# Start-up schedule of the attention phase: clearing of the score pads, order of the first key transposes and modulation sums, and the bound that selects the FFN weight path

A Trainium2 kernel in raw Bass, reviewed for correctness before it was run.

## The reference

~~~python
import numpy as np
import jax
import jax.numpy as jnp
def _softmax(x, axis=-1):
    return jax.nn.softmax(x, axis=axis)
def _gelu(x):
    return jax.nn.gelu(x, approximate=True)
def _silu(x):
    return jax.nn.silu(x)
def _sigmoid(x):
    return jax.nn.sigmoid(x)
def _layernorm(x, axis=-1, eps=1e-05):
    m = jnp.mean(x, axis=axis, keepdims=True)
    v = jnp.var(x, axis=axis, keepdims=True)
    return (x - m) / jnp.sqrt(v + eps)
def _scatter_add(tgt, idx, src, axis=0):
    return tgt.at[idx].add(src)
def _segment_sum(src, seg, n):
    return jax.ops.segment_sum(src, seg, n)
kernel_name = 'mk_adaln_d1_jaxref_r2_1b9895'
def setup_inputs(seed: int=0):
    np.random.seed(seed)
    _w = jnp.asarray
    def _L0_attn_setup():
        import jax, jax.numpy as jnp
        import numpy as np
        B, T, C, H = (2, 512, 512, 16)
        D = C // H
        EPS = 1e-06
        key = jax.random.key(seed)
        k1, k2, k3, k4, k5 = jax.random.split(key, 5)
        s = 0.02
        return {'x': jax.random.normal(k1, (B, T, C), dtype=jnp.float32), 'w_qkv': jax.random.normal(k2, (3 * C, C), dtype=jnp.float32) * s, 'b_qkv': jax.random.normal(k3, (3 * C,), dtype=jnp.float32) * s, 'w_out': jax.random.normal(k4, (C, C), dtype=jnp.float32) * s, 'b_out': jax.random.normal(k5, (C,), dtype=jnp.float32) * s}
    _L0_attn_in = _L0_attn_setup()
    def _L0_ffn_setup():
        import jax, jax.numpy as jnp
        import numpy as np
        DIM = 512
        HIDDEN = 1536
        SCALE = 1.0 / 127.0
        def _dequant(w_int, dtype):
            return w_int.astype(dtype) * jnp.asarray(SCALE, dtype)
        key = jax.random.key(seed)
        k_x, k_g, k_u, k_d = jax.random.split(key, 4)
        x = jax.random.normal(k_x, (4, 1024, DIM), dtype=jnp.float32)
        w_gate = jax.random.randint(k_g, (HIDDEN, DIM), -127, 128, dtype=jnp.int32)
        w_up = jax.random.randint(k_u, (HIDDEN, DIM), -127, 128, dtype=jnp.int32)
        w_down = jax.random.randint(k_d, (DIM, HIDDEN), -127, 128, dtype=jnp.int32)
        return {'x': x, 'w_gate': w_gate, 'w_up': w_up, 'w_down': w_down}
    _L0_ffn_in = _L0_ffn_setup()
    _L0_c = _w((lambda *s: np.random.randn(*s).astype(np.float32) * 0.05)(1, 512))
    _L0_wmod = _w((lambda *s: np.random.randn(*s).astype(np.float32) * 0.05)(512, 6 * 512) * 512 ** (-0.5))
    _d = {'L0_attn_x': _L0_attn_in['x'], 'L0_attn_w_qkv': _L0_attn_in['w_qkv'], 'L0_attn_b_qkv': _L0_attn_in['b_qkv'], 'L0_attn_w_out': _L0_attn_in['w_out'], 'L0_attn_b_out': _L0_attn_in['b_out'], 'L0_ffn_w_gate': _L0_ffn_in['w_gate'], 'L0_ffn_w_up': _L0_ffn_in['w_up'], 'L0_ffn_w_down': _L0_ffn_in['w_down'], 'L0_c': _L0_c, 'L0_wmod': _L0_wmod}
    _x0 = _d['L0_attn_x']
    _d['L0_attn_x'] = jax.random.normal(jax.random.fold_in(jax.random.key(seed), 1), (1, 8192, 512), dtype=_x0.dtype)
    del _x0
    return _d
def reference(L0_attn_x, L0_attn_w_qkv, L0_attn_b_qkv, L0_attn_w_out, L0_attn_b_out, L0_ffn_w_gate, L0_ffn_w_up, L0_ffn_w_down, L0_c, L0_wmod):
    def _L0_attn_ref(x, w_qkv, b_qkv, w_out, b_out):
        import jax, jax.numpy as jnp
        import numpy as np
        B, T, C, H = (2, 512, 512, 16)
        D = C // H
        EPS = 1e-06
        b, t, c = x.shape
        qkv = x @ w_qkv.T + b_qkv
        q, k, v = jnp.split(qkv, 3, axis=-1)
        def to_heads(u):
            return u.reshape(b, t, H, D).transpose(0, 2, 1, 3).astype(jnp.float32)
        q, k, v = (to_heads(q), to_heads(k), to_heads(v))
        q_prime = jax.nn.elu(q) + 1.0
        k_prime = jax.nn.elu(k) + 1.0
        kv_cumsum = jnp.cumsum(jnp.einsum('bhtd,bhte->bhtde', k_prime, v), axis=2)
        context = jnp.einsum('bhtd,bhtde->bhte', q_prime, kv_cumsum)
        norm = jnp.einsum('bhtd,bhtd->bht', q_prime, jnp.cumsum(k_prime, axis=2))
        out = context / (norm[..., None] + EPS)
        out = out.astype(x.dtype).transpose(0, 2, 1, 3).reshape(b, t, c)
        return out @ w_out.T + b_out
    def _L0_ffn_ref(x, w_gate, w_up, w_down):
        import jax, jax.numpy as jnp
        import numpy as np
        DIM = 512
        HIDDEN = 1536
        SCALE = 1.0 / 127.0
        def _dequant(w_int, dtype):
            return w_int.astype(dtype) * jnp.asarray(SCALE, dtype)
        wg = _dequant(w_gate, x.dtype)
        wu = _dequant(w_up, x.dtype)
        wd = _dequant(w_down, x.dtype)
        gate = jnp.einsum('bsd,hd->bsh', x, wg)
        up = jnp.einsum('bsd,hd->bsh', x, wu)
        h = jax.nn.silu(gate) * up
        return jnp.einsum('bsh,dh->bsd', h, wd)
    x = L0_attn_x
    mod = (_silu(L0_c) @ L0_wmod).reshape(L0_c.shape[0], 6, 1, -1)
    sa, ca, ga, sb, cb, gb = (mod[:, 0], mod[:, 1], mod[:, 2], mod[:, 3], mod[:, 4], mod[:, 5])
    ga = (2 * (ga >= 0) - 1) * jnp.maximum(jnp.abs(ga), 0.25)
    gb = (2 * (gb >= 0) - 1) * jnp.maximum(jnp.abs(gb), 0.25)
    h = _layernorm(x, axis=-1) * (1 + ca) + sa
    x = x + ga * _L0_attn_ref(h, L0_attn_w_qkv, L0_attn_b_qkv, L0_attn_w_out, L0_attn_b_out)
    h = _layernorm(x, axis=-1) * (1 + cb) + sb
    x = x + gb * _L0_ffn_ref(h, L0_ffn_w_gate, L0_ffn_w_up, L0_ffn_w_down)
    return x
_drawn_inputs = setup_inputs
def setup_inputs(seed=0):
    import zlib
    import numpy as np
    out = dict(_drawn_inputs(seed))
    spreads = {}
    factors = {'L0_attn_w_qkv': 8.0, 'L0_attn_b_qkv': 8.0, 'L0_attn_w_out': 8.0, 'L0_attn_b_out': 8.0}
    for name, (base, spread) in spreads.items():
        noise = np.random.default_rng([zlib.crc32(name.encode()), seed]).standard_normal(out[name].shape)
        drawn = base * np.exp(spread * noise) if base else spread * noise
        out[name] = jnp.asarray(drawn.astype(out[name].dtype))
    for name, factor in factors.items():
        out[name] = (out[name] * factor).astype(out[name].dtype)
    return out
~~~

## The kernel before

This version passed the check below.

Parts that the change does not touch are left out, as marked.

~~~python
from contextlib import ExitStack
import concourse.bass as bass
from concourse import mybir
F32 = mybir.dt.float32
F32R = mybir.dt.float32r
I32 = mybir.dt.int32
ALU = mybir.AluOpType
ACT = mybir.ActivationFunctionType
P = 128
HD = 32
HG = P // HD
HV = HD + 1
LN_EPS = 1e-5
ATTN_EPS = 1e-6
W_SCALE = 1.0 / 127.0
W_HELD = 100.0
AX = mybir.AxisListType.X
def adaln_block(nc, x, wqkv_t, b_qk, b_v, wout_t, b_out, w_ffn, c_in, wmod_t, out):
    T, C = x.shape
    F = w_ffn.shape[0] // 3 // C
    wg_t, wu_t = (w_ffn[i * C * F:(i + 1) * C * F].rearrange("(k p n) -> p k n", p=P, n=F) for i in (0, 1))
    wd_t = w_ffn[2 * C * F:3 * C * F].rearrange("(k p n) -> p k n", p=P, n=C)
    KC = C // P
    KF = F // P
    H = C // HD
    GV = HG * HV
    CH = P
    TB = 2 * CH
    NB = T // TB
    NT = 4
    FB = NT * P
    NF = T // FB
    assert NB % 2 == 0 and NB >= 6 and NF % 2 == 0 and KC == 4 and KF % 2 == 0
    MID = 1
    SCORE_ORDER = (2, 3, 0, 1)
    TURN_AT = KF - 4
    turn_bank = (6, 7, 4, 5)
    NP = 3 * C * F // (NB * P)
    w_pieces = w_ffn.rearrange("(n p c) -> n p c", p=P, c=NP)
    x_blocks = x.rearrange("(n t p) c -> n p t c", p=P, t=2)
    x_chunks = x.rearrange("(n p) c -> n p c", p=P)
    x1_dram = nc.dram_tensor("x1_dram", (T, C), F32, kind="Internal").ap()
    x1_chunks = x1_dram.rearrange("(n p) c -> n p c", p=P)
    x1_blocks = x1_dram.rearrange("(n t p) c -> n p t c", p=P, t=NT)
    gates_dram = nc.dram_tensor("gates_dram", (2, C), F32, kind="Internal").ap()
    out_blocks = out.rearrange("(n t p) c -> n p t c", p=P, t=NT)
    with ExitStack() as ctx:
        def sem(name):
            return ctx.enter_context(nc.semaphore(name))
        base = (nc.sbuf_base + 63) // 64 * 64
        top = [base]
        def at(name, shape, dtype, offset):
            return nc.alloc_sbuf_tensor_at(name, shape, dtype, offset=offset)
        def sb(name, shape, dtype):
            n = 4
            for s in shape[1:]:
                n *= s
            t = at(name, shape, dtype, top[0])
            top[0] += (n + 31) // 32 * 32
            return t
        ident = sb("ident", (P, P), F32)
        mod_cols = sb("mod_cols", (P, 4 * KC), F32)
        gb_rows = sb("gb_rows", (P, C), F32)
        neg_half = sb("neg_half", (P, NT), F32)
# ... lines 65 to 81 left out
        stage_m = sb("stage_m", (P, 2, KC, C), F32)
        stage_m2 = at("stage_m2", (P, 3, KC, C), F32, stage_at)
        wg = at("wg", (P, KC, F), F32R, stage_at)
        wg_full = at("wg_full", (P, KC, F), F32, stage_at)
        qpad_h = at("qpad_h", (P, KC, HG, CH), F32R, stage_at + KC * F * 4)
        qpad_l = at("qpad_l", (P, KC, HG, CH), F32R, stage_at + (KC * F + KC * HG * CH) * 4)
        assert KC * F == KC * 3 * C and HG * CH == C
        phase1_at = top[0]
# ... lines 90 to 119 left out
        gab_rows = sb("gab_rows", (P, C), F32)
        gates = sb("gates", (P, 4, KC), F32)
        ones_row = sb("ones_row", (P, P), F32)
        piece_at = top[0]
# ... lines 124 to 149 left out
        bank = [ctx.enter_context(nc.psum_tensor(f"bank{b}", (P, 512), F32)) for b in range(8)]
# ... lines 151 to 153 left out
        c_loaded = sem("c_loaded")
        bias_cols_loaded = sem("bias_cols_loaded")
        bias_rows_loaded = sem("bias_rows_loaded")
        silu_ready = sem("silu_ready")
        wmod_loaded = [sem(f"wmod_loaded{s}") for s in range(6)]
        cols_ready = sem("cols_ready")
        wqkv_loaded = [sem(f"wqkv_loaded{k}") for k in range(KC)]
        wqkv_h_ready = sem("wqkv_h_ready")
        wqkv_ready = sem("wqkv_ready")
        wqkv_mid_ready = sem("wqkv_mid_ready")
        wmod_scaled = sem("wmod_scaled")
        wmod_summed = sem("wmod_summed")
        neg_ready = sem("neg_ready")
        gab_ready = sem("gab_ready")
        gates_ready = sem("gates_ready")
        gates_stored = sem("gates_stored")
        gates_loaded = sem("gates_loaded")
        wout_loaded = sem("wout_loaded")
        wout_scaled = sem("wout_scaled")
        wout_h_ready = sem("wout_h_ready")
        wout_ready = sem("wout_ready")
        state_zeroed = sem("state_zeroed")
        setup_step = sem("setup_step")
        wg_loaded = sem("wg_loaded")
        wu_loaded = sem("wu_loaded")
        wd_loaded = sem("wd_loaded")
        x_loaded = [sem("x_loaded0"), sem("x_loaded1")]
        bn_done = sem("bn_done")
        stats_ready = sem("stats_ready")
        var_ready = sem("var_ready")
        rstd_ready = sem("rstd_ready")
        xn_ready = sem("xn_ready")
        x_turned = sem("x_turned")
        hf_ready = sem("hf_ready")
        hh_ready = sem("hh_ready")
        hl_ready = sem("hl_ready")
        qk_done = sem("qk_done")
        qk_read = sem("qk_read")
        elu_parts = sem("elu_parts")
        qk_ready = sem("qk_ready")
        k_turned = sem("k_turned")
        k_rows_ready = sem("k_rows_ready")
        v_done = sem("v_done")
        v_ready = sem("v_ready")
        pads_cleared = sem("pads_cleared")
        pad_h_ready = sem("pad_h_ready")
        pad_l_ready = sem("pad_l_ready")
        scores_done = sem("scores_done")
        masked_ready = sem("masked_ready")
        context_done = sem("context_done")
        den_ready = sem("den_ready")
        rden_ready = sem("rden_ready")
        ctx_ready = sem("ctx_ready")
        state_done = sem("state_done")
        state_ready = sem("state_ready")
        ctx_turned = sem("ctx_turned")
        ctx_h_ready = sem("ctx_h_ready")
        ctx_l_ready = sem("ctx_l_ready")
        out_done = sem("out_done")
        xres_loaded = [sem("xres_loaded0"), sem("xres_loaded1")]
        xres_ready = sem("xres_ready")
        x1_ready = sem("x1_ready")
        x1_stored = [sem("x1_stored0"), sem("x1_stored1")]
        piece_loaded = sem("piece_loaded")
        piece_read = sem("piece_read")
        ends_ready = sem("ends_ready")
        bounds_ready = sem("bounds_ready")
        held_ready = sem("held_ready")
        count_done = sem("count_done")
        count_ready = sem("count_ready")
        full_loaded = sem("full_loaded")
        x1_loaded = [sem("x1_loaded0"), sem("x1_loaded1")]
        f_bn = sem("f_bn")
        f_stats = sem("f_stats")
        f_var = sem("f_var")
        f_rstd = sem("f_rstd")
        f_norm = sem("f_norm")
        f_turned = sem("f_turned")
        f_mod = sem("f_mod")
        f_h = sem("f_h")
        f_l = sem("f_l")
        gu_done = sem("gu_done")
        sil_ready = sem("sil_ready")
        hid_ready = sem("hid_ready")
        hid_h_ready = sem("hid_h_ready")
        hid_l_ready = sem("hid_l_ready")
        down_k = sem("down_k")
        scaled = sem("scaled")
        y_ready = sem("y_ready")
# ... lines 243 to 259 left out
        def _(sp):
# ... lines 261 to 263 left out
            BY_TILE, BY_ROW = "(k p) c -> p k c", "(p k) c -> p k c"
# ... lines 265 to 272 left out
            sp.dma_start(xb[:, 1], x_blocks[1]).then_inc(x_loaded[1], 16)
            sp.wait_ge(cols_ready, 1)
            load_wmod(2, stage_m[:, 0], BY_ROW)
            sp.dma_start(bv_rows[:], b_v.partition_broadcast(P)).then_inc(bias_rows_loaded, 16)
            sp.dma_start(gab_rows[:], b_out.partition_broadcast(P)).then_inc(bias_rows_loaded, 16)
            sp.wait_ge(wqkv_ready, KC - 1)
            sp.wait_ge(wqkv_mid_ready, 1)
            sp.dma_start(stage_m2[:, 2], wout_t.rearrange("(k p) n -> p k n", p=P)).then_inc(wout_loaded, 16)
            for s in (3, 4):
                load_wmod(s, stage_m2[:, s - 3], BY_TILE)
            def spread_gate(i, rows):
                sp.wait_ge(gates_ready, i + 1)
                sp.dma_start(gates_dram[i].rearrange("(p k) -> p k", p=P), gates[:, i]).then_inc(gates_stored, 16)
                sp.wait_ge(gates_stored, 16 * (i + 1))
                sp.dma_start(rows, gates_dram[i].partition_broadcast(P)).then_inc(gates_loaded, 16)
            spread_gate(0, ga_rows)
            sp.wait_ge(wout_ready, 1)
            load_wmod(5, stage_m2[:, 2], BY_ROW)
            def store_x1(chunk, c):
                sp.wait_ge(x1_ready, chunk + 1)
# ... lines 293 to 328 left out
                fstep(2 * j + 2, j + 1, 0, False, True)
                fstep_load(2 * j + 2, 0)
            fstep(NF - 3, None, 1, False, True)
            fstep_load(NF - 3, 1)
            fstep(NF - 2, None, 0, False, True)
            fstep(NF - 1, None, 1, False, False)
            sp.wait_ge(y_stored, 16 * NF)
        @block.gpsimd
        def _(pool):
            pool.memset(ident[:], 0.0)
            pool.memset(causal[:], 1.0)
            pool.memset(neg_half[:], -0.5)
            pool.memset(eps_cols[:], LN_EPS)
            pool.memset(ones_row[:], 1.0)
            pool.memset(v_rows[:], 1.0)
            pool.memset(masked[:, 0], 0.0).then_inc(consts_ready, 1)
            pool.wait_ge(consts_ready, 1)
            pool.affine_select(out=ident[:], in_=ident[:], compare_op=ALU.not_equal, fill=1.0, base=0,
                               pattern=[[-1, P]], channel_multiplier=1)
            pool.affine_select(out=causal[:], in_=causal[:], compare_op=ALU.is_ge, fill=0.0, base=0,
                               pattern=[[1, CH]], channel_multiplier=-1).then_inc(consts_ready, 1)
            def rstd_of(m):
                pool.wait_ge(stats_ready, 2 * m + 2)
                pool.tensor_tensor(var_eps[:, 0:2], mean_var[:, 0:2, 1], eps_cols[:, 0:2], ALU.add).then_inc(var_ready, 1)
                pool.wait_ge(var_ready, m + 1)
                pool.tensor_tensor(rstd[:, 0:2], var_eps[:, 0:2], neg_half[:, 0:2], ALU.pow).then_inc(rstd_ready, 1)
            def f_rstd_of(b):
                pool.wait_ge(f_stats, NT * b + NT)
                pool.tensor_tensor(var_eps[:], mean_var[:, :, 1], eps_cols[:], ALU.add).then_inc(f_var, 1)
                pool.wait_ge(f_var, b + 1)
                pool.tensor_tensor(rstd[:], var_eps[:], neg_half[:], ALU.pow).then_inc(f_rstd, 1)
            def residual(chunk, loads, c):
                pool.wait_ge(xres_loaded[c], 16 * loads)
                if isinstance(chunk, int) and chunk == 0:
                    pool.wait_ge(gab_ready, 1)
                pool.tensor_tensor(xres[:, c], xres[:, c], gab_rows[:], ALU.add).then_inc(xres_ready, 1)
            def scale_wmod(s):
                pool.wait_ge(wmod_loaded[s], 16)
                pool.tensor_tensor(stage_m2[:, s - 3], stage_m2[:, s - 3],
                                   silu_rows[:].unsqueeze(1).broadcast_to((P, KC, C)), ALU.mult).then_inc(wmod_scaled, 1)
            rstd_of(0)
            pool.wait_ge(wqkv_h_ready, MID + 1)
            pool.tensor_tensor(wqkv_l[:, MID], stage_w[:, MID], wqkv_h[:, MID].bitcast(F32), ALU.subtract)\
                .then_inc(wqkv_mid_ready, 1)
            rstd_of(1)
            pool.wait_ge(silu_ready, 1)
            scale_wmod(3)
            scale_wmod(4)
            def step(i, half, parity, first, has_x, has_proj):
                if not has_proj:
                    pool.wait_ge(v_done, 2 * NB)
                    pool.dma_start(wu[:], wu_t).then_inc(wu_loaded, 16)
                    pool.dma_start(wd[:], wd_t).then_inc(wd_loaded, 16)
                if first:
                    scale_wmod(5)
                residual(2 * i, i + 1, 0)
                if has_x:
                    rstd_of(i + 2)
                elif has_proj:
                    f_rstd_of(0)
                residual(2 * i + 1, i + 1, 1)
                if first:
                    pool.wait_ge(wmod_summed, 3 * KC)
                    pool.dma_start(wg[:], wg_t).then_inc(wg_loaded, 16)
            phase1_blocks(pool, step)
            pool.wait_ge(count_ready, 1)
            held = pool.value_load(count[0:1, 0:1], min_val=0, max_val=P)
            with pool.If(held != P):
                for loaded in (wg_loaded, wu_loaded, wd_loaded):
                    pool.wait_ge(loaded, 16)
                pool.dma_start(wg_full[:], wg_t).then_inc(full_loaded, 16)
                pool.dma_start(wu_full[:], wu_t).then_inc(full_loaded, 16)
                pool.dma_start(wd_full[:], wd_t).then_inc(full_loaded, 16)
            with pool.Fori(1, NF) as b:
                f_rstd_of(b)
        @block.scalar
        def _(act):
            act.wait_ge(c_loaded, 16)
            act.activation(silu_rows[:], products[:], ACT.Silu).then_inc(silu_ready, 1)
            def turn_in(m, banks=ring):
                for u in range(2):
                    act.wait_ge(x_turned, 2 * m + u + 1)
                    if u == 0:
                        act.wait_ge(hl_ready, 2 * m)
                    for q in range(2):
                        k = 2 * u + q
                        act.activation(hf[:, k], banks[u][:, q * TB:(q + 1) * TB], ACT.Identity,
                                       bias=mod_cols[:, k:k + 1],
                                       scale=mod_cols[:, KC + k:KC + k + 1]).then_inc(hf_ready, 1)
            def turn_in_first():
                for u in range(2):
                    act.wait_ge(x_turned, u + 1)
                    for q in range(2):
                        k = 2 * u + q
                        act.activation(hf[:, k], ring[u][:, q * TB:(q + 1) * TB], ACT.Identity,
                                       bias=mod_cols[:, k:k + 1],
                                       scale=mod_cols[:, KC + k:KC + k + 1]).then_inc(hf_ready, 1)
            def elu(n, g, b):
                act.wait_ge(qk_done, 4 * n + g + 1)
                if g >= 2:
                    act.wait_ge(qk_ready, 4 * n + g - 1)
                for s in range(2):
                    act.activation(e_part[:, g % 2, s], ring[b][:, s * TB:(s + 1) * TB], ACT.Relu,
                                   bias=neg_bqk_cols[:, s * KC + g:s * KC + g + 1], scale=-1.0)
                for s in range(2):
                    last = act.activation(r_part[:, g % 2, s], ring[b][:, s * TB:(s + 1) * TB], ACT.Relu,
                                          bias=bqk_cols[:, s * KC + g:s * KC + g + 1])
                last.then_inc(qk_read, 1)
                act.wait_ge(qk_read, 4 * n + g + 1)
                act.activation(e_part[:, g % 2], e_part[:, g % 2], ACT.Exp, scale=-1.0).then_inc(elu_parts, 1)
            def k_in(n, u, from_bank, parity):
                act.wait_ge(k_turned, 2 * n + u + 1)
                act.activation(k_rows[:, parity, :, 2 * u:2 * u + 2, :],
                               from_bank[:, :].rearrange("p (g c d) -> p c g d", g=2, c=2), ACT.Copy)\
                   .then_inc(k_rows_ready, 1)
            def spread_high(chunk, parity, c):
                for j in range(HG):
                    rows = slice(HD * j, HD * (j + 1))
                    act.activation(qpad_h[rows, :, j], qk[rows, parity, :, 0, c * CH:(c + 1) * CH], ACT.Copy)
                act.activation(k_h[:], qk[:, parity, :, 1, c * CH:(c + 1) * CH], ACT.Copy).then_inc(pad_h_ready, 1)
            def ctx_split(chunk, c, from_bank):
                act.wait_ge(ctx_turned, chunk + 1)
                act.activation(ctx_h[:, c], from_bank[:, :].rearrange("p (k t) -> p k t", k=KC), ACT.Copy)\
                   .then_inc(ctx_h_ready, 1)
            def wqkv_high(k):
                act.wait_ge(wqkv_loaded[k], 16)
                act.activation(wqkv_h[:, k], stage_w[:, k], ACT.Copy).then_inc(wqkv_h_ready, 1)
            wqkv_high(0)
            act.wait_ge(cols_ready, 1)
            turn_in_first()
            for k in range(1, KC):
                wqkv_high(k)
            act.wait_ge(bias_cols_loaded, 16)
            act.wait_ge(neg_ready, 1)
            for g in range(3):
                elu(0, g, g % 2)
            k_in(0, 0, bank[0], 0)
            elu(0, 3, 1)
            turn_in(1, bank[2:4])
            act.wait_ge(pads_cleared, 1)
            act.wait_ge(qk_ready, 4)
            spread_high(0, 0, 0)
            k_in(0, 1, bank[1], 0)
            act.wait_ge(wout_scaled, 1)
            act.activation(wout_h[:], stage_m2[:, 2], ACT.Copy).then_inc(wout_h_ready, 1)
            def sum_wmod():
                for s, cols in ((3, mod_cols[:, 2 * KC:3 * KC]), (4, mod_cols[:, 3 * KC:4 * KC]), (5, gates[:, 1])):
                    act.wait_ge(wmod_scaled, s - 2)
                    for k in range(KC):
                        act.activation(stage_m2[:, s - 3, k], stage_m2[:, s - 3, k], ACT.Copy,
                                       accum_out=cols[:, k:k + 1]).then_inc(wmod_summed, 1)
            def step(i, half, parity, first, has_x, has_proj):
                if not first:
                    ctx_split(2 * i - 1, 1, ring[0])
                if has_proj:
                    elu(i + 1, 0, 1)
                act.wait_ge(scores_done, 8 * i + 4)
                spread_high(2 * i + 1, parity, 1)
                if has_proj:
                    elu(i + 1, 1, 0)
                    elu(i + 1, 2, 1)
                    elu(i + 1, 3, 0)
                    k_in(i + 1, 0, ring[0], 1 - parity)
                if first:
                    sum_wmod()
                if has_proj:
                    act.wait_ge(scores_done, 8 * i + 8)
                    act.wait_ge(qk_ready, 4 * i + 8)
                    spread_high(2 * i + 2, 1 - parity, 0)
                if not has_proj:
                    for k in range(KC - 1):
                        turn_in_block0(k)
                ctx_split(2 * i, 0, ring[1])
                if not has_proj:
                    turn_in_block0(KC - 1)
                if has_proj:
                    k_in(i + 1, 1, ring[0], 1 - parity)
                if has_x:
                    turn_in(i + 2)
            def turn_in_block0(k):
                act.wait_ge(f_turned, k + 1)
                if k == 0:
                    act.wait_ge(piece_read, 2 * NB)
                else:
                    act.wait_ge(f_l, k)
                act.activation(gf_first[:], ring[0][:], ACT.Identity, bias=mod_cols[:, 2 * KC + k:2 * KC + k + 1],
                               scale=mod_cols[:, 3 * KC + k:3 * KC + k + 1]).then_inc(f_mod, 1)
            phase1_blocks(act, step)
            def f_turn_in(b, pair):
                for k in (2 * pair, 2 * pair + 1):
                    act.wait_ge(f_turned, KC * b + k + 1)
                    act.wait_ge(f_l, KC * b + k - 1)
                    act.activation(gf[:, k % 2], bank[turn_bank[k]][:], ACT.Identity,
                                   bias=mod_cols[:, 2 * KC + k:2 * KC + k + 1],
                                   scale=mod_cols[:, 3 * KC + k:3 * KC + k + 1]).then_inc(f_mod, 1)
            def silu(b, k):
                act.wait_ge(gu_done, KF * b + k + 1)
                if not (isinstance(b, int) and b == 0 and k < 2):
                    act.wait_ge(hid_ready, KF * b + k - 1)
                act.activation(sil[:, k % 2], bank[4 + 2 * (k % 2)][:], ACT.Silu, scale=W_SCALE)\
                   .then_inc(sil_ready, 1)
            def hid_split(b, k):
                act.wait_ge(hid_ready, KF * b + k + 1)
                if not (isinstance(b, int) and b == 0 and k < 4):
                    act.wait_ge(down_k, KF * b + k - 3)
                act.activation(hid_h[:, k % 4], hid[:, k % 2], ACT.Copy).then_inc(hid_h_ready, 1)
            def fstep(b, half, parity, first, has_next):
                silu(b, 0)
                if first:
# ... lines 538 to 547 left out
        def _(dve):
# ... lines 549 to 587 left out
            def spread_low(chunk, parity, c):
                dve.wait_ge(pad_h_ready, chunk + 1)
                for j in range(HG):
                    rows = slice(HD * j, HD * (j + 1))
                    dve.tensor_tensor(qpad_l[rows, :, j], qk[rows, parity, :, 0, c * CH:(c + 1) * CH],
                                      qpad_h[rows, :, j].bitcast(F32), ALU.subtract)
                dve.tensor_tensor(k_l[:], qk[:, parity, :, 1, c * CH:(c + 1) * CH], k_h[:].bitcast(F32),
                                  ALU.subtract).then_inc(pad_l_ready, 1)
# ... lines 596 to 636 left out
            def weights_held():
                dve.wait_ge(ends_ready, 2 * NB + 1)
                dve.tensor_scalar(w_held[:, 0:1], w_ends[:, 0:1], W_HELD, None, ALU.is_le).then_inc(bounds_ready, 1)
                dve.tensor_scalar(w_held[:, 1:2], w_ends[:, 1:2], -W_HELD, None, ALU.is_ge).then_inc(bounds_ready, 1)
                dve.wait_ge(bounds_ready, 2)
                dve.tensor_tensor(w_held[:, 2:3], w_held[:, 0:1], w_held[:, 1:2], ALU.mult).then_inc(held_ready, 1)
# ... lines 643 to 651 left out
                dve.wait_ge(f_rstd, b + 1)
                if isinstance(b, int) and b == 0:
                    dve.wait_ge(x_turned, 2 * NB)
                    dve.wait_ge(hl_ready, 2 * NB)
                else:
                    dve.wait_ge(f_turned, KC * b)
                for t in range(NT):
                    dve.tensor_scalar(x1n[:, t], x1b[parity][:, t], mean_var[:, t, 0:1], rstd[:, t:t + 1],
                                      ALU.subtract, ALU.mult).then_inc(f_norm, 1)
            steps = [0]
            def link(ins):
                steps[0] += 1
                ins.then_inc(setup_step, 1)
                dve.wait_ge(setup_step, steps[0])
            link(dve.memset(head_mask[:], 0.0))
            dve.memset(w_ends[:], 0.0).then_inc(ends_ready, 1)
            for j in range(HG):
                last = dve.memset(head_mask[HD * j:HD * j + HD, HV * j:HV * j + HV], 1.0)
            link(last)
            def modulate(s, wm, cols):
                dve.wait_ge(wmod_loaded[s], 16)
                for k in range(KC):
                    link(dve.scalar_tensor_tensor(out=products[:], in0=wm(k), scalar=1.0, in1=silu_rows[:],
                                                  op0=ALU.mult, op1=ALU.mult, accum_out=cols[:, k:k + 1]))
            def gate(i):
                g, sgn, mag = gates[:, i], gates[:, 2], gates[:, 3]
                link(dve.tensor_scalar(sgn, g, 0.0, 2.0, ALU.is_ge, ALU.mult))
                link(dve.tensor_scalar(sgn, sgn, -1.0, None, ALU.add))
                link(dve.tensor_scalar(mag, g, -1.0, 0.25, ALU.mult, ALU.max))
                link(dve.tensor_tensor(mag, g, mag, ALU.max))
                return dve.tensor_tensor(g, sgn, mag, ALU.mult)
            def wqkv_low(k):
                dve.wait_ge(wqkv_h_ready, k + 1)
                dve.tensor_tensor(wqkv_l[:, k], stage_w[:, k], wqkv_h[:, k].bitcast(F32), ALU.subtract)\
                   .then_inc(wqkv_ready, 1)
            normalise(0, 1, 0)
            dve.wait_ge(silu_ready, 1)
            modulate(0, lambda k: stage_m[:, 0, k], mod_cols[:, 0:KC])
            normalise2(0, 0)
            modulate(1, lambda k: stage_m[:, 1, k], mod_cols[:, KC:2 * KC])
            dve.tensor_scalar(mod_cols[:, KC:2 * KC], mod_cols[:, KC:2 * KC], 1.0, None, ALU.add)\
               .then_inc(cols_ready, 1)
            wqkv_low(0)
            split_h(0)
            dve.memset(qpad_l[:].bitcast(F32), 0.0)
            wqkv_low(2)
            wqkv_low(3)
            dve.wait_ge(bias_cols_loaded, 16)
            dve.tensor_scalar(neg_bqk_cols[:], bqk_cols[:], -1.0, None, ALU.mult).then_inc(neg_ready, 1)
            normalise(1, 1, 1)
            normalise2(1, 1)
            modulate(2, lambda k: stage_m[:, 0, k], gates[:, 0])
            gate(0).then_inc(gates_ready, 1)
            elu_sum(0, 0, 0)
            dve.memset(qpad_h[:].bitcast(F32), 0.0).then_inc(pads_cleared, 1)
            elu_sum(0, 1, 0)
            elu_sum(0, 2, 0)
            dve.wait_ge(state_zeroed, 1)
            mask_state()
            elu_sum(0, 3, 0)
            spread_low(0, 0, 0)
            dve.wait_ge(bias_rows_loaded, 32)
            values(0, 0, 0, 0)
            values(0, 1, 0, 1)
            dve.wait_ge(gates_loaded, 16)
            dve.wait_ge(wout_loaded, 16)
            dve.tensor_tensor(stage_m2[:, 2], stage_m2[:, 2], ga_rows.unsqueeze(1).broadcast_to((P, KC, C)), ALU.mult)\
               .then_inc(wout_scaled, 1)
            dve.tensor_tensor(gab_rows[:], gab_rows[:], ga_rows, ALU.mult).then_inc(gab_ready, 1)
            split_h(1)
            dve.wait_ge(wout_h_ready, 1)
            dve.tensor_tensor(wout_l[:], stage_m2[:, 2], wout_h[:].bitcast(F32), ALU.subtract).then_inc(wout_ready, 1)
            def finish_modulation():
                dve.wait_ge(wmod_summed, 3 * KC)
                link(dve.tensor_scalar(mod_cols[:, 3 * KC:4 * KC], mod_cols[:, 3 * KC:4 * KC], 1.0, None, ALU.add))
                link(gate(1))
                dve.tensor_scalar(gates[:, 1], gates[:, 1], W_SCALE, W_SCALE, ALU.mult, ALU.mult)\
                   .then_inc(gates_ready, 1)
            def step(i, half, parity, first, has_x, has_proj):
                other = 1 - parity
                if not first:
                    ctx_low(2 * i - 1, 1, ring[0])
                mask_scores(2 * i)
                if has_proj:
                    elu_sum(i + 1, 0, other)
                spread_low(2 * i + 1, parity, 1)
                if has_proj:
                    elu_sum(i + 1, 1, other)
                if has_x:
                    normalise(i + 2, half + 2, parity)
                elif has_proj:
                    f_stats_of(0, 1, 0)
                piece_range(i)
                if not has_proj:
                    weights_held()
                if has_proj:
                    elu_sum(i + 1, 2, other)
                context(2 * i)
                if has_proj:
                    elu_sum(i + 1, 3, other)
                dve.wait_ge(state_done, 2 * i + 1)
                mask_state()
                if not first:
                    add_residual(2 * i - 1, 1, ring[1])
                if not has_proj:
# ... lines 757 to 852 left out
        def _(pe):
# ... lines 854 to 882 left out
            def scores(chunk, places):
                for n in places:
# ... lines 885 to 889 left out
                    for q in range(3):
                        last = pe.matmul(bank[g][:], (k_h, k_h, k_l)[q][:, g],
                                         (qpad_h, qpad_l, qpad_h)[q][:, g].rearrange("p j t -> p (j t)"),
                                         start=(q == 0), stop=(q == 2))
                    last.then_inc(scores_done, 1)
# ... lines 895 to 902 left out
                u = n // (H // 2)
                at_col = (n % (H // 2)) * HV
                last = pe.matmul(bank[u][:, at_col:at_col + HV], masked[:, g, j], v_rows[:, parity, c, n * HV:(n + 1) * HV],
                                 start=False, stop=(n % (H // 2) == H // 2 - 1), skip_group_check=True)
                if n == H - 1:
                    last.then_inc(context_done, 1)
            def add_to_state(parity, c):
                for g in range(KC):
                    last = pe.matmul(state_bank[g // 2][:, (g % 2) * GV:(g % 2 + 1) * GV], k_rows[:, parity, c, g],
                                     v_rows[:, parity, c, g * GV:(g + 1) * GV], start=False, stop=True,
                                     skip_group_check=True)
                last.then_inc(state_done, 1)
            def turn_ctx(chunk, to_bank):
                pe.wait_ge(ctx_ready, chunk + 1)
                for k in range(KC):
                    last = pe.transpose(to_bank[:, k * P:(k + 1) * P], ctx_rows[:, k * P:(k + 1) * P], ident[:])
                last.then_inc(ctx_turned, 1)
            def out_matmul(c, d, to_bank):
                k, q = d // 3, d % 3
                last = pe.matmul(to_bank[:, :], (ctx_h, ctx_l, ctx_h)[q][:, c, k], (wout_h, wout_h, wout_l)[q][:, k],
                                 start=(d == 0), stop=(d == 11))
                if d == 11:
                    last.then_inc(out_done, 1)
            pe.wait_ge(consts_ready, 2)
            for u in range(2):
                last = pe.matmul(state_bank[u][:, 0:2 * GV], masked[:, 0, 0],
                                 masked[:, 0].rearrange("p j t -> p (j t)")[:, 0:2 * GV], start=True, stop=True)
            last.then_inc(state_zeroed, 1)
            pe.wait_ge(xn_ready, 2)
            turn_x(0, 0)
            turn_x(0, 1)
            pe.wait_ge(hl_ready, 2)
            pe.wait_ge(hf_ready, 4)
            for g in range(4):
                if g >= 2:
                    pe.wait_ge(qk_read, g - 1)
                for d in range(24):
                    if g == 0 and d < 12 and d % 3 == 0:
                        k = d // 3
                        if k == MID:
                            pe.wait_ge(wqkv_mid_ready, 1)
                        else:
                            pe.wait_ge(wqkv_ready, k + (k < MID))
                    qk_matmul(g, d, g % 2)
                if g == 2:
                    turn_k(0, 0, bank[0], 0)
                    pe.wait_ge(xn_ready, 4)
                    for u in range(2):
                        turn_x(1, u, bank[2:4])
            for c in range(2):
                pe.wait_ge(qk_read, 3 + c)
                for d in range(12):
                    v_matmul(c, d, c)
                if c == 0:
                    turn_k(0, 1, bank[1], 0)
            pe.wait_ge(k_rows_ready, 2)
            pe.wait_ge(hf_ready, 8)
            def step(i, half, parity, first, has_x, has_proj):
                n, other = i + 1, 1 - parity
                scores(2 * i, (0, 1))
                if not first:
                    if has_proj:
                        pe.wait_ge(hf_ready, 4 * n + 2)
                    else:
                        pe.wait_ge(k_rows_ready, 2 * i + 2)
                    turn_ctx(2 * i - 1, ring[0])
                scores(2 * i, (2, 3))
                if has_proj:
                    pe.wait_ge(hf_ready, 4 * n + 4)
                    for d in range(24):
                        if d in (0, 6):
                            pe.wait_ge(hl_ready, 2 * n + 1 + d // 6)
                        qk_matmul(0, d, 1)
                    if not first:
                        pe.wait_ge(ctx_l_ready, 2 * i)
                    for d in range(24):
                        qk_matmul(1, d, 0)
                from_state(2 * i, parity, 0)
                if has_proj:
                    pe.wait_ge(qk_read, 4 * n + 1)
                pe.wait_ge(v_ready, 2 * i + 1)
                for h in range(H):
                    context_matmul(2 * i, parity, 0, h)
                    if has_proj:
                        for d in range(h * 24 // H, (h + 1) * 24 // H):
                            qk_matmul(2, d, 1)
                if has_proj:
                    pe.wait_ge(qk_read, 4 * n + 2)
                    for d in range(24):
# ... lines 992 to 1130 left out
_IN_ORDER = ("x", "wqkv_t", "b_qk", "b_v", "wout_t", "b_out", "w_ffn", "c_in", "wmod_t")
def kernel(**inputs):
# ... lines 1133 to 1138 left out
    C = x.shape[2]
# ... lines 1140 to 1153 left out
    for name in _IN_ORDER:
        a = _np.ascontiguousarray(laid[name])
        arrays[f"in_{name}"] = a
        args.append(nc.dram_tensor(f"in_{name}", a.shape, _mybir.dt.from_np(a.dtype), kind="ExternalInput").ap())
    out = nc.dram_tensor("out_x", laid["x"].shape, _mybir.dt.float32, kind="ExternalOutput").ap()
# ... lines 1159 to 1162 left out
~~~

## The change

The change shortens the start-up before the pipelined attention blocks. Clearing `qpad_l` moves from the Vector engine to GpSimd, with a semaphore for each pad. The four first ELU groups now run back to back before the first key transpose is read, and the row sums of modulation parts 3 and 4 move out of the first step into start-up gaps on the Scalar engine. `W_HELD` becomes 4096, so that integer weights which float32r holds exactly take the short FFN path.

~~~diff
--- before.py
+++ after.py
@@ -12,9 +12,9 @@
 HV = HD + 1
 LN_EPS = 1e-5
 ATTN_EPS = 1e-6
 W_SCALE = 1.0 / 127.0
-W_HELD = 100.0
+W_HELD = 4096.0
 AX = mybir.AxisListType.X
 def adaln_block(nc, x, wqkv_t, b_qk, b_v, wout_t, b_out, w_ffn, c_in, wmod_t, out):
     T, C = x.shape
     F = w_ffn.shape[0] // 3 // C
@@ -194,9 +194,10 @@
         k_turned = sem("k_turned")
         k_rows_ready = sem("k_rows_ready")
         v_done = sem("v_done")
         v_ready = sem("v_ready")
-        pads_cleared = sem("pads_cleared")
+        pad_h_cleared = sem("pad_h_cleared")
+        pad_l_cleared = sem("pad_l_cleared")
         pad_h_ready = sem("pad_h_ready")
         pad_l_ready = sem("pad_l_ready")
         scores_done = sem("scores_done")
         masked_ready = sem("masked_ready")
@@ -369,8 +370,10 @@
             rstd_of(0)
             pool.wait_ge(wqkv_h_ready, MID + 1)
             pool.tensor_tensor(wqkv_l[:, MID], stage_w[:, MID], wqkv_h[:, MID].bitcast(F32), ALU.subtract)\
                 .then_inc(wqkv_mid_ready, 1)
+            pool.wait_ge(cols_ready, 1)
+            pool.memset(qpad_l[:].bitcast(F32), 0.0).then_inc(pad_l_cleared, 1)
             rstd_of(1)
             pool.wait_ge(silu_ready, 1)
             scale_wmod(3)
             scale_wmod(4)
@@ -459,25 +462,25 @@
             for k in range(1, KC):
                 wqkv_high(k)
             act.wait_ge(bias_cols_loaded, 16)
             act.wait_ge(neg_ready, 1)
-            for g in range(3):
+            for g in range(4):
                 elu(0, g, g % 2)
             k_in(0, 0, bank[0], 0)
-            elu(0, 3, 1)
             turn_in(1, bank[2:4])
-            act.wait_ge(pads_cleared, 1)
+            act.wait_ge(pad_h_cleared, 1)
             act.wait_ge(qk_ready, 4)
             spread_high(0, 0, 0)
             k_in(0, 1, bank[1], 0)
+            def sum_wmod(s, cols):
+                act.wait_ge(wmod_scaled, s - 2)
+                for k in range(KC):
+                    act.activation(stage_m2[:, s - 3, k], stage_m2[:, s - 3, k], ACT.Copy,
+                                   accum_out=cols[:, k:k + 1]).then_inc(wmod_summed, 1)
+            sum_wmod(3, mod_cols[:, 2 * KC:3 * KC])
             act.wait_ge(wout_scaled, 1)
             act.activation(wout_h[:], stage_m2[:, 2], ACT.Copy).then_inc(wout_h_ready, 1)
-            def sum_wmod():
-                for s, cols in ((3, mod_cols[:, 2 * KC:3 * KC]), (4, mod_cols[:, 3 * KC:4 * KC]), (5, gates[:, 1])):
-                    act.wait_ge(wmod_scaled, s - 2)
-                    for k in range(KC):
-                        act.activation(stage_m2[:, s - 3, k], stage_m2[:, s - 3, k], ACT.Copy,
-                                       accum_out=cols[:, k:k + 1]).then_inc(wmod_summed, 1)
+            sum_wmod(4, mod_cols[:, 3 * KC:4 * KC])
             def step(i, half, parity, first, has_x, has_proj):
                 if not first:
                     ctx_split(2 * i - 1, 1, ring[0])
                 if has_proj:
@@ -489,9 +492,9 @@
                     elu(i + 1, 2, 1)
                     elu(i + 1, 3, 0)
                     k_in(i + 1, 0, ring[0], 1 - parity)
                 if first:
-                    sum_wmod()
+                    sum_wmod(5, gates[:, 1])
                 if has_proj:
                     act.wait_ge(scores_done, 8 * i + 8)
                     act.wait_ge(qk_ready, 4 * i + 8)
                     spread_high(2 * i + 2, 1 - parity, 0)
@@ -692,9 +695,8 @@
             dve.tensor_scalar(mod_cols[:, KC:2 * KC], mod_cols[:, KC:2 * KC], 1.0, None, ALU.add)\
                .then_inc(cols_ready, 1)
             wqkv_low(0)
             split_h(0)
-            dve.memset(qpad_l[:].bitcast(F32), 0.0)
             wqkv_low(2)
             wqkv_low(3)
             dve.wait_ge(bias_cols_loaded, 16)
             dve.tensor_scalar(neg_bqk_cols[:], bqk_cols[:], -1.0, None, ALU.mult).then_inc(neg_ready, 1)
@@ -702,14 +704,15 @@
             normalise2(1, 1)
             modulate(2, lambda k: stage_m[:, 0, k], gates[:, 0])
             gate(0).then_inc(gates_ready, 1)
             elu_sum(0, 0, 0)
-            dve.memset(qpad_h[:].bitcast(F32), 0.0).then_inc(pads_cleared, 1)
             elu_sum(0, 1, 0)
+            dve.memset(qpad_h[:].bitcast(F32), 0.0).then_inc(pad_h_cleared, 1)
             elu_sum(0, 2, 0)
             dve.wait_ge(state_zeroed, 1)
             mask_state()
             elu_sum(0, 3, 0)
+            dve.wait_ge(pad_l_cleared, 1)
             spread_low(0, 0, 0)
             dve.wait_ge(bias_rows_loaded, 32)
             values(0, 0, 0, 0)
             values(0, 1, 0, 1)
@@ -943,9 +946,9 @@
                             pe.wait_ge(wqkv_mid_ready, 1)
                         else:
                             pe.wait_ge(wqkv_ready, k + (k < MID))
                     qk_matmul(g, d, g % 2)
-                if g == 2:
+                if g == 3:
                     turn_k(0, 0, bank[0], 0)
                     pe.wait_ge(xn_ready, 4)
                     for u in range(2):
                         turn_x(1, u, bank[2:4])
~~~

## The check

The check is the build for the chip, then a run in the instruction-level simulator with its race detector on. The run must end, and the outputs must be finite and agree with the reference within bounds. The ways it can end:

A. it passes
B. a data race: two accesses to the same memory (SBUF, PSUM or DRAM) that nothing orders, a PSUM bank conflict among them
C. a semaphore race: a wait that different increments can meet, or an increment or clear that is not ordered with a wait and can change what the wait sees
D. deadlock or hang: instructions wait on each other for ever, whether the build finds the cycle, the simulator stops, or the run times out
E. NaN or inf turns up in an output or on the way
F. wrong values: finite, but they differ from the reference by more than the check allows
G. a read of memory that was never written or still holds another tile's data, or an access out of bounds
H. the build refuses the kernel: no space, an operand or instruction that the hardware rules do not allow, or a check of the builder such as low-precision accumulation
I. the chip stops the program with an error

## The review, before the run

**`qpad_l`, cleared by GpSimd.** It starts at `stage_at + (KC*F + KC*HG*CH)*4`, which is 32768 bytes past `stage_at`. If `stage_w` fills the first 24576 bytes, as the assertion `KC * F == KC * 3 * C and HG * CH == C` indicates, these are the bytes of `stage_m[:, 1]`.
- Their last reader is `modulate(1, ...)` on the Vector engine. Every instruction there goes through `link`, and `cols_ready` rises after them. `pool.wait_ge(cols_ready, 1)` therefore orders the memset after those reads, and after the DMA that filled the bytes.
- `wqkv_low(0)` and `split_h(0)` may now overlap the memset. They touch `stage_w`, the weight halves and the activation buffers, not these bytes.
- The next writer is `spread_low(0, 0, 0)`, now behind `dve.wait_ge(pad_l_cleared, 1)`. The tensor engine reads after `pad_l_ready`, which follows.
- The GPSIMD Engine Reference says consecutive Pool instructions are no barrier between its cores. The next Pool work, `rstd_of(1)`, shares no bytes with the memset.

**`qpad_h`.** It occupies the bytes of `stage_m[:, 0]`. The memset still follows the linked `modulate(2, ...)`. The Scalar engine waits for `pad_h_cleared` before `spread_high(0, 0, 0)`. One increment meets one wait on each new semaphore.

**GpSimd progress.** `cols_ready` needs only `rstd_of(0)` from GpSimd, which is issued earlier. `wqkv_h_ready >= 2` already implies `cols_ready`, because `wqkv_high(1)` follows the Scalar engine's own wait on it. The new wait closes no cycle.

**Tensor and Scalar order.**
- Group 2 needs `qk_read >= 1` and group 3 needs `qk_read >= 2`. `elu(0,0)` and `elu(0,1)` supply these without any transpose.
- `elu(0,3,1)` needs `qk_done >= 4` and `qk_ready >= 2`. Both come before `turn_k(0, 0, ...)`, so placing `k_in` after it is consistent with moving `turn_k` to `g == 3`.
- `elu_sum(0,3)` follows `elu(0,3)`, so `qk_ready` reaches 4 for `turn_k(0, 1, ...)` and `spread_high`.
- `e_part[:, 1]` and `r_part[:, 1]` are reused under `qk_ready >= 2`.

**PSUM.** Banks 0 to 3 serve the scores, so the start-up transposes in `bank[0]`, `bank[1]` and `bank[2:4]` look separate from `ring`. The value matmuls keep `qk_read >= 3` and `>= 4`. Scores start after `k_rows_ready >= 2` and `hf_ready >= 8`, when these banks have been read. The PSUM page's rule that two engines must not share a bank and quadrant at one time is met by these waits.

**Modulation sums.** `sum_wmod(3)`, `(4)` and `(5)` wait for `wmod_scaled` at 1, 2 and 3. Each adds 4, so `wmod_summed` still reaches `3 * KC = 12`, which `finish_modulation` and the `wg` load require.
- Parts 3 and 4 are loaded before SP waits for `gates_ready` or `wout_ready`, and GpSimd scales them before its steps. Neither wait depends on `wout_h_ready`.
- Part 5 keeps its place in the first step, after `wout_ready` allows its load.
- The new writes to `mod_cols[:, 2*KC:]` overlap no column read by `turn_in`.

**Weight bound.** The integers lie in [-127, 127]. At 100 every partition was almost certain to fail the test, so the fallback with `wg_full` ran. At 4096 all 128 partitions pass, and `pool.If(held != P)` is skipped. Integers up to 127 need seven significant bits. The activations are still split into high and low parts, so the short path should lose little if float32r keeps about twelve bits, which the bound of 4096 suggests.

**Least trusted place.** The switch of FFN path deserves the least trust. The earlier pass exercised the fallback, and the tensor-engine code that selects and runs the short path is not shown. The bodies of `turn_k` and `turn_x` are also not shown, but their new positions are later on the same engine. No visible line still names `pads_cleared`, and one extra semaphore is small against the 256 on the core, of which some are reserved.

Chances: A 88%, B 3%, C 1%, D 3%, E 0.5%, F 2.5%, G 1%, H 0.8%, I 0.2%.

Forecast: A

## The result

The version passed the check.

## Why

The pass fits the lines that are shown. Five places carry the risk.

**The low pad, now cleared on another engine.** `qpad_l` starts 32768 bytes past `stage_at`. That appears to be `stage_m[:, 1]`, if `stage_w` fills the first 24576 bytes.
- The last readers there are the linked instructions of `modulate(1, ...)`. Each `link` ends in `dve.wait_ge(setup_step, steps[0])`, and `cols_ready` rises only after them. `pool.wait_ge(cols_ready, 1)` therefore puts the memset after the reads.
- `wqkv_h_ready >= MID + 1 = 2` gives the same order, because the Scalar engine waits for `cols_ready` before `wqkv_high(1)`.
- A memset moved above both waits would have had nothing to order it against the modulation reads (not run).
- At the other end, `dve.wait_ge(pad_l_cleared, 1)` stands before `spread_low(0, 0, 0)`. The zeros should reach the tensor engine through that wait and the later `pad_l_ready`, whose own wait lies in lines that are left out.

**The high pad.** `qpad_h` appears to lie over `stage_m[:, 0]`, which part 2 refills. Its memset still follows the linked `modulate(2, ...)`. `spread_high(0, 0, 0)` waits for `pad_h_cleared`.

**The modulation sums.** On the Scalar engine, `sum_wmod(3, ...)` stands before the copy that raises `wout_h_ready`, and `sum_wmod(4, ...)` stands after it.
- SP loads parts 3 and 4 before it waits for `gates_ready` or `wout_ready`. GpSimd scales both before its first step. So `wmod_scaled` reaches 2 without `wout_h_ready`.
- Part 5 is different. Its load follows `sp.wait_ge(wout_ready, 1)`, and `wout_ready` needs `wout_h_ready`.
- Placed before the `wout_h` copy, `sum_wmod(5, ...)` would make the Scalar engine wait, through GpSimd, SP and the Vector engine, for its own later copy. That would be a deadlock (not run). The change keeps part 5 in the first step.
- The count is unchanged: three parts of four increments give `3 * KC = 12`. The wait in `finish_modulation` and the one before the `wg` load both ask for that number.

**The first groups and transposes.** `elu(0, 3, 1)` waits for `qk_done >= 4` and `qk_ready >= 2`. Groups 2 and 3 on the tensor engine wait for `qk_read >= 1` and `>= 2`. None of these needs `turn_k(0, 0, ...)`, so the transposes can follow group 3 while `k_in` follows `elu(0, 3, 1)`. The value matmuls keep their waits for `qk_read >= 3` and `>= 4`.

**The weight bound.** Each partition meets 3 * 512 * 1536 / 128 = 18432 weights drawn from [-127, 127]. With a bound of 100 a partition would almost surely fail the test. With 4096 every partition meets it, so the visible code should give `held == P` and skip the reload. Integers up to 127 need seven significant bits, and the result agreed with the reference.

The evidence does not settle several things. The code that counts the held partitions, the tensor engine's FFN path, the layout of `stage_w` and `ring`, and the bodies of `turn_k` and `turn_x` are left out. No tool text names the path taken or the size of the error. No run isolates one of the changes.

## On a chip

No chip run is shown, so neither the time saved at start-up nor the rounding of float32r operands on silicon is established. The Trainium skill's page "PSUM — Partial Sum Buffer" states that two engines on one bank and quadrant at once raise an error and can corrupt data, so the moved transposes still rely on their waits there. Some of those waits lie in bodies that are left out.

## The review in hindsight

The forecast of A was right. Two steps decided it. The first tied the GpSimd memset to the old contents of its bytes: the linked reads of `modulate(1, ...)` finish before `cols_ready`, and `pad_l_cleared` guards the next writer. The second checked that parts 3 and 4 can be loaded and scaled without `wout_h_ready`, which is the dependency that could have closed a cycle.

The review also noticed that `wqkv_h_ready >= 2` already implies `cols_ready`, so the added wait could not introduce a new cycle. It named the FFN path switch as the least trusted place and rested it on seven-bit integers and an assumed width for float32r. The pass is consistent with that assumption, but does not measure it.

The account of why part 5 cannot move ahead of the `wout_h` copy could have gone further. The review says its place is kept "after `wout_ready` allows its load", without tracing that a place before that copy would make the Scalar engine wait on itself.

## What to carry to other kernels

When a clear moves to another engine, find what else lives in those bytes. The clear needs an order after the last access to the old contents and before the first access, write or read, to the new. When a wait moves earlier in one engine's stream, follow its producer back through every engine and check that the chain does not return to a later instruction of the same stream. When a threshold selects between paths, evaluate it on the real input range, because an earlier pass may have run only the other path.
